# A change to a kernel

A Trainium2 kernel in Tile for eight cores. Each change is traced through the code before it is run; then its result is given, and at the end why.

## The inputs

From the reference program:

~~~python
kernel_name = 'mk_adaln_d1_jaxref_r4_17a8f1'
_drawn_inputs = setup_float32
def setup_float32(seed: int=0):
    np.random.seed(seed)
    _w = jnp.asarray
    def _L0_attn_setup():
        import jax, jax.numpy as jnp
        import numpy as np
        B, S, D_MODEL, D_K = (4, 512, 256, 1)
        D_QKV = D_MODEL * D_K
        MASK_NEG = -9000000000000000.0
        def _scaled_dot_product_attention(q, k, v):
            d_k = k.shape[-1]
            scores = jnp.einsum('bqd,bkd->bqk', q, k) / jnp.sqrt(jnp.float32(d_k))
            scores = jnp.triu(scores, k=0)
            scores = jnp.where(scores == 0, MASK_NEG, scores)
            attn = jax.nn.softmax(scores, axis=-1)
            return jnp.einsum('bqk,bkd->bqd', attn, v)
        key = jax.random.key(0)
        kx, kw = jax.random.split(key)
        x = jax.random.normal(kx, (B, S, D_MODEL), dtype=jnp.float32)
        W = jax.random.normal(kw, (D_MODEL, 3 * D_QKV), dtype=jnp.float32) * (1.0 / np.sqrt(D_MODEL))
        return {'x': x, 'W': W}
    _L0_attn_in = _L0_attn_setup()
    def _L0_ffn_setup():
        import jax, jax.numpy as jnp
        import numpy as np
        TOP_K = 2
        key = jax.random.key(0)
        k1, k2, k3, k4, k5 = jax.random.split(key, 5)
        B, S, D, F, E = (2, 256, 256, 512, 8)
        return {'x': jax.random.normal(k1, (B, S, D), dtype=jnp.float32), 'router_kernel_DE': jax.random.normal(k2, (D, E), dtype=jnp.float32) * 0.02, 'kernel_gating_EDF': jax.random.normal(k3, (E, D, F), dtype=jnp.float32) * 0.02, 'kernel_up_EDF': jax.random.normal(k4, (E, D, F), dtype=jnp.float32) * 0.02, 'kernel_down_EFD': jax.random.normal(k5, (E, F, D), dtype=jnp.float32) * 0.02}
    _L0_ffn_in = _L0_ffn_setup()
    _L0_c = _w((lambda *s: np.random.randn(*s).astype(np.float32) * 0.05)(4, 256))
    _L0_wmod = _w((lambda *s: np.random.randn(*s).astype(np.float32) * 0.05)(256, 6 * 256) * 256 ** (-0.5))
    _d = {'L0_attn_x': _L0_attn_in['x'], 'L0_attn_W': _L0_attn_in['W'], 'L0_ffn_router_kernel_DE': _L0_ffn_in['router_kernel_DE'], 'L0_ffn_kernel_gating_EDF': _L0_ffn_in['kernel_gating_EDF'], 'L0_ffn_kernel_up_EDF': _L0_ffn_in['kernel_up_EDF'], 'L0_ffn_kernel_down_EFD': _L0_ffn_in['kernel_down_EFD'], 'L0_c': _L0_c, 'L0_wmod': _L0_wmod}
    _x0 = _d['L0_attn_x']
    _d['L0_attn_x'] = jax.random.normal(jax.random.fold_in(jax.random.key(0), 1), (4, 1024, 256), dtype=_x0.dtype)
    del _x0
    return _d
def setup_float32(seed=0):
    import zlib
    import numpy as np
    out = dict(_drawn_inputs(seed))
    spreads = {}
    factors = {'L0_ffn_router_kernel_DE': 8.0,
     'L0_ffn_kernel_gating_EDF': 8.0,
     'L0_ffn_kernel_up_EDF': 8.0,
     'L0_ffn_kernel_down_EFD': 8.0}
    for name, (base, spread) in spreads.items():
        noise = np.random.default_rng([zlib.crc32(name.encode()), seed]).standard_normal(out[name].shape)
        drawn = base * np.exp(spread * noise) if base else spread * noise
        out[name] = jnp.asarray(drawn.astype(out[name].dtype))
    for name, factor in factors.items():
        out[name] = (out[name] * factor).astype(out[name].dtype)
    return out
def setup_inputs():
    return {k: jnp.asarray(v).astype(jnp.bfloat16) for k, v in setup_float32(0).items()}
~~~

## The kernel

This version passes the check below.

~~~python
import concourse.bass as bass
import concourse.tile as tile
from concourse import mybir
from concourse.masks import make_identity
BF = mybir.dt.bfloat16
F32 = mybir.dt.float32
U32 = mybir.dt.uint32
ALU = mybir.AluOpType
ACT = mybir.ActivationFunctionType
AX = mybir.AxisListType
NEG = -9.0e15
CAP = 96
def input_shard_spec():
    return {
        "L0_attn_x": (("core_a", "core_b"), None, None),
        "L0_c": (("core_a", "core_b"), None),
    }
def kernel(tc, ins, outs):
    nc = tc.nc
    x = ins["L0_attn_x"]
    W = ins["L0_attn_W"]
    R = ins["L0_ffn_router_kernel_DE"]
    Kg = ins["L0_ffn_kernel_gating_EDF"]
    Ku = ins["L0_ffn_kernel_up_EDF"]
    Kd = ins["L0_ffn_kernel_down_EFD"]
    cin = ins["L0_c"]
    Wm = ins["L0_wmod"]
    out = outs[0]
    pid = nc.partition_id()
    half = pid % 2
    ET = mybir.EngineType
    with (
        tc.sbuf_pool(name="const", bufs=1) as cp,
        tc.sbuf_pool(name="work", bufs=2) as wp,
        tc.psum_pool(name="ps", bufs=4) as pp,
        tc.psum_pool(name="ps2", bufs=2) as pp2,
    ):
        xk = cp.tile([128, 4, 2, 256], BF, name="xk")
        xv = x[0].rearrange("(t p two) d -> p t two d", p=128, two=2)
        cT = cp.tile([128, 2], BF, name="cT")
        Wmt = cp.tile([128, 2, 1536], BF, name="Wmt")
        Wmv = Wm.rearrange("(t p) f -> p t f", p=128)
        Wt = cp.tile([128, 2, 768], BF, name="Wt")
        Wv_ = W.rearrange("(t p) f -> p t f", p=128)
        nc.sync.dma_start(out=xk[:, 2:4], in_=xv[:, 2:4])
        with nc.allow_non_contiguous_dma(reason="small column load"):
            nc.scalar.dma_start(out=cT[:], in_=cin[0].rearrange("(t p) -> p t", p=128))
        nc.sync.dma_start(out=Wt[:, :, 0:512], in_=Wv_[:, :, 0:512])
        nc.sync.dma_start(out=Wmt[:, :, 0:512], in_=Wmv[:, :, 0:512])
        nc.sync.dma_start(out=xk[:, 0:2], in_=xv[:, 0:2])
        nc.sync.dma_start(out=Wmt[:, :, 512:768], in_=Wmv[:, :, 512:768])
        nc.sync.dma_start(out=Wt[:, :, 512:768], in_=Wv_[:, :, 512:768])
        nc.sync.dma_start(out=Wmt[:, :, 768:1536], in_=Wmv[:, :, 768:1536])
        Rt = cp.tile([128, 2, 8], BF, name="Rt")
        nc.sync.dma_start(out=Rt[:], in_=R.rearrange("(t p) e -> p t e", p=128))
        Kgt = cp.tile([128, 8, 2, 512], BF, name="Kgt")
        Kut = cp.tile([128, 8, 2, 512], BF, name="Kut")
        Kdt = cp.tile([128, 8, 4, 256], BF, name="Kdt")
        for e in range(8):
            nc.sync.dma_start(out=Kgt[:, e], in_=Kg[e].rearrange("(t p) f -> p t f", p=128))
            nc.sync.dma_start(out=Kut[:, e], in_=Ku[e].rearrange("(t p) f -> p t f", p=128))
            nc.sync.dma_start(out=Kdt[:, e], in_=Kd[e].rearrange("(t p) f -> p t f", p=128))
        nc.scalar.preload_act_table_set("natural_log_exp_and_others")
        wz = cp.tile([128, 512], BF, name="wz")
        nc.vector.memset(wz[:], 0.0)
        eps = cp.tile([128, 1], F32, name="eps")
        nc.vector.memset(eps[:], 1e-5)
        ident = cp.tile([128, 128], BF, name="ident")
        make_identity(nc, ident[:])
        tri = cp.tile([128, 130], BF, name="tri")
        nc.gpsimd.memset(tri[:], 0.0)
        nc.gpsimd.affine_select(
            out=tri[:], in_=tri[:], pattern=[[1, 130]], compare_op=ALU.is_ge,
            fill=NEG, base=-1, channel_multiplier=-1,
        )
        identf = cp.tile([128, 128], F32, name="identf")
        make_identity(nc, identf[:])
        cumL = cp.tile([128, 128], BF, name="cumL")
        nc.gpsimd.memset(cumL[:], 1.0)
        nc.gpsimd.affine_select(
            out=cumL[:], in_=cumL[:], pattern=[[1, 128]], compare_op=ALU.is_gt,
            fill=0.0, base=0, channel_multiplier=-1,
        )
        onesb = cp.tile([128, 128], BF, name="onesb")
        nc.gpsimd.memset(onesb[:], 1.0)
        io8 = cp.tile([128, 8], F32, name="io8")
        nc.gpsimd.iota(io8[:], pattern=[[1, 8]], base=0, channel_multiplier=0, allow_small_or_imprecise_dtypes=True)
        ioS = cp.tile([128, CAP], BF, name="ioS")
        nc.gpsimd.iota(ioS[:], pattern=[[1, CAP]], base=1, channel_multiplier=0, allow_small_or_imprecise_dtypes=True)
        nhalf = cp.tile([128, 8], F32, name="nhalf")
        nc.gpsimd.memset(nhalf[:], -0.5)
        ecst = cp.tile([128, 16], F32, name="ecst")
        nc.gpsimd.memset(ecst[:], 2.718281828459045)
        sc = cp.tile([128, 2], F32, name="sc")
        scb = cp.tile([128, 2], BF, name="scb")
        scB = cp.tile([128, 2, 128], BF, name="scB")
        modc = cp.tile([128, 8], F32, name="modc")
        SA, CA, SB, CB = 0, 2, 4, 6
        def mod_pe(gs):
            ps = pp.tile([128, 512], F32, name="modc_ps", tag="mm")
            for m, g in enumerate(gs):
                for dt in range(2):
                    for kt in range(2):
                        nc.tensor.matmul(
                            ps[:, m * 2 + dt : m * 2 + dt + 1],
                            lhsT=Wmt[:, kt, g * 256 + dt * 128 : g * 256 + dt * 128 + 128],
                            rhs=scb[:, kt : kt + 1], start=(kt == 0), stop=(kt == 1),
                        )
            return ps
        st1 = cp.tile([128, 4, 6], F32, name="st1")
        rs1 = cp.tile([128, 4, 2], F32, name="rs1")
        n1 = cp.tile([128, 4, 2, 256], BF, name="n1")
        nT = cp.tile([128, 2, 4, 256], BF, name="nT")
        def bn1(t):
            nc.vector.bn_stats(out=st1[:, t], in_=xk[:, t].rearrange("p j d -> p d j"))
        def rstd1(t0):
            sv6 = st1[:, t0 : t0 + 2].rearrange("p t (j k) -> p t j k", k=3)
            nc.scalar.activation(out=rs1[:, t0 : t0 + 2], in_=sv6[:, :, :, 2], func=ACT.Ln, bias=eps[:], scale=1.0 / 256)
            nc.scalar.activation(out=rs1[:, t0 : t0 + 2], in_=rs1[:, t0 : t0 + 2], func=ACT.Exp, scale=-0.5)
        def norm1(t, eng=None):
            for j in range(2):
                (eng or nc.vector).tensor_scalar(out=n1[:, t, j], in0=xk[:, t, j], scalar1=st1[:, t, 3 * j + 1 : 3 * j + 2],
                                        scalar2=rs1[:, t, j : j + 1], op0=ALU.subtract, op1=ALU.mult)
        def nT_pe(g):
            tps = []
            for dt in range(2):
                tp = pp.tile([128, 512], BF, name="tp", tag="mm")
                for jj in range(4):
                    nc.tensor.transpose(tp[:, jj * 128 : jj * 128 + 128],
                                        n1[:, 2 * g + jj // 2, jj % 2, dt * 128 : dt * 128 + 128], ident[:])
                tps.append(tp)
            return tps
        def nT_ev(g, tps):
            for dt in range(2):
                dst = nT[:, dt, 2 * g : 2 * g + 2].rearrange("p a b -> p (a b)")
                if dt == 0:
                    nc.scalar.copy(out=dst, in_=tps[dt][:])
                else:
                    nc.vector.tensor_copy(out=dst, in_=tps[dt][:])
        wT = cp.tile([128, 2, 2, 256], BF, name="wT")
        cas = cp.tile([128, 2], F32, name="cas")
        sab = cp.tile([128, 2], BF, name="sab")
        M1 = cp.tile([128, 2, 256], BF, name="M1")
        q0 = cp.tile([128, 2], BF, name="q0")
        g0c = cp.tile([128, 2], F32, name="g0c")
        GT = cp.tile([128, 2, 4, 128], BF, name="GT")
        mask = cp.tile([128, 256], BF, name="mask")
        def G_pe(g):
            gps = []
            for d2 in range(2):
                gp = pp.tile([128, 512], F32, name="gps", tag="mm")
                for d1 in range(2):
                    nc.tensor.matmul(gp[:, 0:256], lhsT=M1[:, d1, d2 * 128 : d2 * 128 + 128],
                                     rhs=nT[:, d1, 2 * g : 2 * g + 2, bass.ds(half * 128, 128)],
                                     start=(d1 == 0), stop=(d1 == 1))
                gps.append(gp)
            return gps
        def G_ev(g, gps):
            for d2 in range(2):
                dst = GT[:, d2, 2 * g : 2 * g + 2].rearrange("p a b -> p (a b)")
                src = gps[d2][:, 0:256]
                if d2 == 0:
                    nc.scalar.activation(out=dst, in_=src, func=ACT.Identity, scale=modc[:, CA + d2 : CA + d2 + 1],
                                         bias=g0c[:, d2 : d2 + 1])
                else:
                    nc.vector.tensor_scalar(out=dst, in0=src, scalar1=modc[:, CA + d2 : CA + d2 + 1],
                                            scalar2=g0c[:, d2 : d2 + 1], op0=ALU.mult, op1=ALU.add)
        gab = cp.tile([128, 512], F32, name="gab")
        gw = cp.tile([128, 256], F32, name="gw")
        gsv = cp.tile([128, 512], F32, name="gsv")
        gbr = cp.tile([128, 256], F32, name="gbr")
        def gate_pe(g):
            gp = pp.tile([128, 512], F32, name="gp", tag="mm")
            for kt in range(2):
                nc.tensor.matmul(gp[:, 0:256], lhsT=scB[:, kt], rhs=Wmt[:, kt, g * 256 : g * 256 + 256],
                                 start=(kt == 0), stop=(kt == 1))
            if g == 2:
                for dt in range(2):
                    nc.tensor.matmul(gp[:, 256:512], lhsT=saB[:, dt], rhs=Wt[:, dt, 512:768],
                                     start=(dt == 0), stop=(dt == 1))
                nc.scalar.copy(out=gsv[:], in_=gp[:])
                return gsv
            nc.scalar.copy(out=gbr[:], in_=gp[:, 0:256])
            return gbr
        def gate_ev(k, gp, part=None):
            dst = gab[:, k * 256 : k * 256 + 256]
            if part in (None, 0):
                nc.vector.tensor_scalar(out=gw[:], in0=gp[:, 0:256], scalar1=0.0, scalar2=-1.0e30, op0=ALU.is_lt,
                                        op1=ALU.mult)
            if part in (None, 1):
                nc.vector.scalar_tensor_tensor(out=gw[:], in0=gp[:, 0:256], scalar=0.25, in1=gw[:], op0=ALU.max, op1=ALU.add)
            if part in (None, 2):
                nc.vector.scalar_tensor_tensor(out=dst, in0=gp[:, 0:256], scalar=-0.25, in1=gw[:], op0=ALU.min, op1=ALU.max)
        Wv = cp.tile([128, 2, 256], BF, name="Wv")
        sv = cp.tile([128, 256], F32, name="sv")
        xr = cp.tile([128, 4, 256], F32, name="xr")
        saB = cp.tile([128, 2, 128], BF, name="saB")
        Rf = cp.tile([128, 2, 8], F32, name="Rf")
        Rc = cp.tile([128, 2, 8], F32, name="Rc")
        bR = cp.tile([128, 8], F32, name="bR")
        sbB = cp.tile([128, 2, 128], F32, name="sbB")
        o256 = cp.tile([128, 128], F32, name="o256")
        nc.gpsimd.memset(o256[:], 1.0 / 256.0)
        def sv_ev(sv_ps):
            nc.vector.tensor_tensor(out=sv[:], in0=sv_ps[:, 256:512], in1=gab[:, 0:256], op=ALU.mult)
            for t in (2, 3, 0, 1):
                nc.gpsimd.tensor_tensor(out=xr[:, t], in0=xk[:, t, bass.ds(half, 1), :].squeeze(1), in1=sv[:], op=ALU.add)
        def Wv_ev():
            for dt in range(2):
                nc.vector.scalar_tensor_tensor(out=Wv[:, dt], in0=Wt[:, dt, 512:768], scalar=modc[:, CA + dt : CA + dt + 1],
                                               in1=gab[:, 0:256], op0=ALU.mult, op1=ALU.mult)
        def router_pool():
            nc.gpsimd.tensor_copy(out=Rf[:], in_=Rt[:])
            nc.gpsimd.tensor_tensor(out=Rc[:], in0=Rf[:], in1=modc[:, CB : CB + 2].unsqueeze(2).to_broadcast([128, 2, 8]),
                                    op=ALU.mult)
            nc.gpsimd.tensor_copy(out=sbB[:], in_=modc[:, SB : SB + 2].unsqueeze(2).to_broadcast([128, 2, 128]))
        def router_pe():
            r_ps = pp.tile([128, 512], F32, name="r_ps", tag="mm")
            for dt in range(2):
                nc.tensor.matmul(r_ps[:, 0:8], lhsT=o256[:], rhs=Rc[:, dt], start=(dt == 0), stop=(dt == 1))
            for dt in range(2):
                nc.tensor.matmul(r_ps[:, 8:16], lhsT=sbB[:, dt], rhs=Rf[:, dt], start=(dt == 0), stop=(dt == 1))
            return r_ps
        def router_ev(r_ps):
            nc.vector.tensor_tensor(out=Rc[:], in0=Rc[:], in1=r_ps[:, 0:8].unsqueeze(1).to_broadcast([128, 2, 8]),
                                    op=ALU.subtract)
            nc.vector.tensor_copy(out=bR[:], in_=r_ps[:, 8:16])
        PT = cp.tile([128, 8, 512], BF, name="PT")
        rsum = cp.tile([128, 4], F32, name="rsum")
        x2 = cp.tile([128, 4, 256], F32, name="x2")
        UT = cp.tile([128, 2, 512], BF, name="UT")
        nTf = nT[:].rearrange("p a t k -> p a (t k)")
        def S_pe(t):
            nk = 1024 - 256 * t
            S = pp2.tile([128, 1024], F32, name="S", tag="S")
            for c0 in range(0, nk, 512):
                cw = min(512, nk - c0)
                for kt in range(2):
                    nc.tensor.matmul(S[:, c0 : c0 + cw], lhsT=GT[:, kt, t],
                                     rhs=nTf[:, kt, 256 * t + c0 : 256 * t + c0 + cw],
                                     start=(kt == 0), stop=(kt == 1 and c0 > 0))
                if c0 == 0:
                    nc.tensor.matmul(S[:, 0:256], lhsT=ident[:], rhs=mask[:], start=False, stop=True)
            return S
        def S_max(t, S):
            nk = 1024 - 256 * t
            nm = wp.tile([128, 1], F32, name="nm", bufs=4)
            nc.vector.tensor_reduce(out=nm[:], in_=S[:, 0:nk], axis=AX.X, op=ALU.max, negate=True)
            return nm
        def S_exp(t, S, nm):
            nk = 1024 - 256 * t
            P = wp.tile([128, 1024], BF, name="P")
            sm = wp.tile([128, 1], F32, name="sm", bufs=4)
            nc.scalar.activation(out=P[:, 0:nk], in_=S[:, 0:nk], func=ACT.Exp, bias=nm[:], scale=1.0, accum_out=sm[:])
            return P, sm
        def PT_pe(t, P, j0):
            nk = 1024 - 256 * t
            jn = min(4, nk // 128 - j0)
            tp = pp.tile([128, 512], BF, name="tpP", tag="mm")
            for jj in range(jn):
                nc.tensor.transpose(tp[:, jj * 128 : jj * 128 + 128], P[:, (j0 + jj) * 128 : (j0 + jj) * 128 + 128], ident[:])
            return tp, jn
        def PT_ev(t, j0, r, eng):
            tp, jn = r
            o = PT[:, 2 * t + j0 : 2 * t + j0 + jn, t * 128 : t * 128 + 128]
            i = tp[:, 0 : jn * 128].rearrange("p (a b) -> p a b", b=128)
            if eng == "v":
                nc.vector.tensor_copy(out=o, in_=i)
            else:
                nc.scalar.copy(out=o, in_=i)
        def rsum_ev(t, sm):
            nc.vector.reciprocal(rsum[:, t : t + 1], sm[:])
        def U_pe(g):
            ups = []
            js = [j for j in range(7, 4 * g + 1, -1)] + [4 * g + 1, 4 * g]
            for dt in range(2):
                up = pp.tile([128, 512], F32, name="ups", tag="mm")
                for i, j in enumerate(js):
                    w = 256 if j >= 4 * g + 2 else 128
                    nc.tensor.matmul(up[:, 0:w], lhsT=n1[:, j // 2, j % 2, dt * 128 : dt * 128 + 128],
                                     rhs=PT[:, j, 256 * g : 256 * g + w], start=(i == 0), stop=(i == len(js) - 1))
                ups.append(up)
            return ups
        def U_ev(g, ups):
            for dt in range(2):
                nc.scalar.copy(out=UT[:, dt, 256 * g : 256 * g + 256], in_=ups[dt][:, 0:256])
        def O_pe(g):
            ops = pp.tile([128, 512], F32, name="ops", tag="mm")
            for i in range(2):
                t = 2 * g + i
                for dt in range(2):
                    nc.tensor.matmul(ops[:, i * 256 : i * 256 + 256], lhsT=UT[:, dt, t * 128 : t * 128 + 128],
                                     rhs=Wv[:, dt], start=(dt == 0), stop=(dt == 1))
            return ops
        def O_ev(g, ops):
            for i in range(2):
                t = 2 * g + i
                nc.vector.scalar_tensor_tensor(out=x2[:, t], in0=ops[:, i * 256 : i * 256 + 256],
                                               scalar=rsum[:, t : t + 1], in1=xr[:, t], op0=ALU.mult, op1=ALU.add)
        st = {}
        def route(g, on_act):
            x2g = x2[:, 2 * g : 2 * g + 2]
            xT = cp.tile([128, 2, 256], F32, name=f"xT_{g}")
            tps = []
            for dt in range(2):
                tp = pp.tile([128, 512], F32, name="tp2", tag="mm")
                for i in range(2):
                    nc.tensor.transpose(tp[:, i * 128 : i * 128 + 128], x2[:, 2 * g + i, dt * 128 : dt * 128 + 128], identf[:])
                tps.append(tp)
            s6 = cp.tile([128, 6], F32, name=f"s6_{g}")
            nc.vector.bn_stats(out=s6[:], in_=x2g.rearrange("p j d -> p d j"))
            rs = cp.tile([128, 2], F32, name=f"rs_{g}")
            var = s6[:].rearrange("p (j k) -> p j k", k=3)[:, :, 2]
            if not on_act:
                nc.vector.tensor_scalar(out=rs[:], in0=var, scalar1=1.0 / 256, scalar2=1e-5, op0=ALU.mult, op1=ALU.add)
                nc.gpsimd.tensor_tensor(out=rs[:], in0=rs[:], in1=nhalf[:, 0:2], op=ALU.pow)
            nc.scalar.copy(out=xT[:, 0], in_=tps[0][:, 0:256])
            nc.vector.tensor_copy(out=xT[:, 1], in_=tps[1][:, 0:256])
            if on_act:
                nc.scalar.activation(out=rs[:], in_=var, func=ACT.Ln, bias=eps[:], scale=1.0 / 256)
                nc.scalar.activation(out=rs[:], in_=rs[:], func=ACT.Exp, scale=-0.5)
            n2b = cp.tile([128, 2, 256], BF, name=f"n2b_{g}")
            for i in range(2):
                nc.gpsimd.tensor_scalar(out=n2b[:, i], in0=x2[:, 2 * g + i], scalar1=s6[:, 3 * i + 1 : 3 * i + 2],
                                        scalar2=rs[:, i : i + 1], op0=ALU.subtract, op1=ALU.mult)
            yield 0
            lg_ps = pp.tile([128, 512], F32, name="lg_ps", tag="mm")
            for i in range(2):
                for dt in range(2):
                    nc.tensor.matmul(lg_ps[:, i * 8 : i * 8 + 8], lhsT=xT[:, dt, i * 128 : i * 128 + 128], rhs=Rc[:, dt],
                                     start=(dt == 0), stop=(dt == 1))
            lg = cp.tile([128, 2, 8], F32, name=f"lg_{g}")
            mx = cp.tile([128, 2, 8], F32, name=f"mx_{g}")
            ix = cp.tile([128, 2, 8], U32, name=f"ix_{g}")
            for i in range(2):
                nc.vector.scalar_tensor_tensor(out=lg[:, i], in0=lg_ps[:, i * 8 : i * 8 + 8], scalar=rs[:, i : i + 1],
                                               in1=bR[:], op0=ALU.mult, op1=ALU.add)
            for i in range(2):
                nc.vector.max(out=mx[:, i], in_=lg[:, i])
            dl = cp.tile([128, 2, 8], F32, name=f"dl_{g}")
            nc.vector.tensor_tensor(out=dl[:], in0=mx[:], in1=mx[:, :, 0:1].to_broadcast([128, 2, 8]), op=ALU.subtract)
            pe = cp.tile([128, 2, 8], F32, name=f"pe_{g}")
            if on_act:
                nc.scalar.activation(out=pe[:], in_=dl[:], func=ACT.Exp)
            else:
                nc.gpsimd.tensor_tensor(out=pe[:].rearrange("p a b -> p (a b)"), in0=ecst[:],
                                        in1=dl[:].rearrange("p a b -> p (a b)"), op=ALU.pow)
            for i in range(2):
                nc.vector.max_index(out=ix[:, i], in_max=mx[:, i], in_values=lg[:, i])
            oh = cp.tile([128, 2, 2, 8], BF, name=f"oh_{g}")
            nc.vector.tensor_tensor(out=oh[:], in0=io8[:].unsqueeze(1).unsqueeze(1).to_broadcast([128, 2, 2, 8]),
                                    in1=ix[:, :, 0:2].unsqueeze(3).to_broadcast([128, 2, 2, 8]), op=ALU.is_equal)
            mk = cp.tile([128, 2, 8], BF, name=f"mk_{g}")
            nc.vector.tensor_tensor(out=mk[:], in0=oh[:, :, 0], in1=oh[:, :, 1], op=ALU.add)
            def weights1():
                dp = cp.tile([128, 2], F32, name=f"dp_{g}")
                ps = cp.tile([128, 2], F32, name=f"ps_{g}")
                nc.vector.tensor_reduce(out=ps[:], in_=pe[:], axis=AX.X, op=ALU.add)
                nc.vector.reciprocal(ps[:], ps[:])
                nc.vector.tensor_tensor(out=dp[:], in0=pe[:, :, 1], in1=pe[:, :, 0], op=ALU.subtract)
                nc.vector.tensor_tensor(out=dp[:], in0=dp[:], in1=ps[:], op=ALU.mult)
                if on_act:
                    nc.scalar.activation(out=dp[:], in_=dp[:], func=ACT.Exp)
                else:
                    nc.gpsimd.tensor_tensor(out=dp[:], in0=ecst[:, 0:2], in1=dp[:], op=ALU.pow)
                return dp, ps
            if on_act:
                dp, ps = weights1()
            yield 1
            pos = pp.tile([128, 512], F32, name="pos", tag="mm")
            nc.tensor.matmul(pos[:, 0:8], lhsT=cumL[:], rhs=mk[:, 0], start=True, stop=True)
            nc.tensor.matmul(pos[:, 8:16], lhsT=onesb[:], rhs=mk[:, 0], start=True, stop=False)
            nc.tensor.matmul(pos[:, 8:16], lhsT=cumL[:], rhs=mk[:, 1], start=False, stop=True)
            selv = cp.tile([128, 2, 8, 2], BF, name=f"selv_{g}")
            nc.vector.scalar_tensor_tensor(out=selv[:].rearrange("p a b c -> p (a b) c"),
                                           in0=pos[:, 0:16].unsqueeze(2).to_broadcast([128, 16, 2]), scalar=1.0,
                                           in1=mk[:].rearrange("p a b -> p (a b)").unsqueeze(2).to_broadcast([128, 16, 2]),
                                           op0=ALU.add, op1=ALU.mult)
            sel = cp.tile([128, 2, 8, CAP], BF, name=f"sel_{g}")
            def mk_sel(eh):
                for i in range(2):
                    nc.vector.tensor_tensor(
                        out=sel[:, i, 4 * eh : 4 * eh + 4].rearrange("p e (s two) -> p e s two", two=2),
                        in0=ioS[:].rearrange("p (s two) -> p s two", two=2).unsqueeze(1).to_broadcast([128, 4, CAP // 2, 2]),
                        in1=selv[:, i, 4 * eh : 4 * eh + 4].unsqueeze(2).to_broadcast([128, 4, CAP // 2, 2]), op=ALU.is_equal)
            mk_sel(0)
            mk_sel(1)
            yield 2
            XT = cp.tile([128, 2, 8, CAP], BF, name=f"XT_{g}")
            st[g] = [XT, None, None]
            for eh in range(2):
                if eh == 1:
                    yield 2.5
                for dt in range(2):
                    xp = pp.tile([128, 512], F32, name="xp", tag="mm")
                    for i in range(2):
                        nc.tensor.matmul(xp[:, 0 : 4 * CAP], lhsT=n2b[:, i, dt * 128 : dt * 128 + 128],
                                         rhs=sel[:, i, 4 * eh : 4 * eh + 4],
                                         start=(i == 0), stop=(i == 1))
                    dst = XT[:, dt, 4 * eh : 4 * eh + 4].rearrange("p a b -> p (a b)")
                    if dt == 0:
                        nc.scalar.activation(out=dst, in_=xp[:, 0 : 4 * CAP], func=ACT.Identity,
                                             scale=modc[:, CB + dt : CB + dt + 1], bias=modc[:, SB + dt : SB + dt + 1])
                    else:
                        nc.vector.tensor_scalar(out=dst, in0=xp[:, 0 : 4 * CAP], scalar1=modc[:, CB + dt : CB + dt + 1],
                                                scalar2=modc[:, SB + dt : SB + dt + 1], op0=ALU.mult, op1=ALU.add)
            yield 3
            if not on_act:
                dp, ps = weights1()
            w12 = cp.tile([128, 2, 2], F32, name=f"w12_{g}")
            nc.vector.tensor_scalar_add(ps[:], dp[:], 1.0)
            nc.vector.reciprocal(w12[:, :, 0], ps[:])
            nc.vector.tensor_tensor(out=w12[:, :, 1], in0=w12[:, :, 0], in1=dp[:], op=ALU.mult)
            wt = cp.tile([128, 2, 8], BF, name=f"wt_{g}")
            wv = cp.tile([128, 2, 2, 8], F32, name=f"wv_{g}")
            nc.vector.tensor_tensor(out=wv[:], in0=oh[:], in1=w12[:].unsqueeze(3).to_broadcast([128, 2, 2, 8]), op=ALU.mult)
            nc.vector.tensor_tensor(out=wt[:], in0=wv[:, :, 0], in1=wv[:, :, 1], op=ALU.add)
            yield 4
            sT = cp.tile([CAP, 8, 2, 128], BF, name=f"sT_{g}")
            st[g][1] = sT
            for eq in range(2):
                tp = pp.tile([CAP, 4, 2, 128], BF, name="tpS", tag="mm")
                for e in range(4):
                    for i in range(2):
                        nc.tensor.transpose(tp[:, e, i], sel[:, i, 4 * eq + e], ident[:])
                nc.vector.tensor_copy(out=sT[:, 4 * eq : 4 * eq + 4], in_=tp[:])
                yield 5 + eq
            ws_ps = pp.tile([128, 512], F32, name="ws_ps", tag="mm")
            for e in range(8):
                for i in range(2):
                    nc.tensor.matmul(ws_ps[0:CAP, e : e + 1], lhsT=sel[:, i, e], rhs=wt[:, i, e : e + 1],
                                     start=(i == 0), stop=(i == 1))
            ws = cp.tile([CAP, 8], F32, name=f"ws_{g}")
            nc.vector.tensor_copy(out=ws[:], in_=ws_ps[0:CAP, 0:8])
            st[g][2] = ws
            yield 7
        ob = cp.tile([128, 2, 2, 256], BF, name="ob")
        accs = {}
        def up_proj(g, e):
            XT = st[g][0]
            gu = pp2.tile([128, 2, 512], F32, name="gu", tag="S")
            for m, K in ((0, Kgt), (1, Kut)):
                for f in range(4):
                    for dt in range(2):
                        nc.tensor.matmul(gu[:, m, f * CAP : f * CAP + CAP], lhsT=K[:, e, dt, f * 128 : f * 128 + 128],
                                         rhs=XT[:, dt, e], start=(dt == 0), stop=(dt == 1))
            sg = wp.tile([128, 4 * CAP], BF, name="sg", bufs=3)
            nc.scalar.activation(out=sg[:], in_=gu[:, 0, 0 : 4 * CAP], func=ACT.Silu)
            fu = wp.tile([128, 4, CAP], BF, name="fu", bufs=3)
            nc.vector.tensor_tensor(out=fu[:].rearrange("p a b -> p (a b)"), in0=sg[:], in1=gu[:, 1, 0 : 4 * CAP], op=ALU.mult)
            return fu
        def down_proj(g, e, fu):
            ws = st[g][2]
            yp = pp.tile([128, 512], F32, name="yp", tag="mm")
            for f in range(4):
                nc.tensor.matmul(yp[0:CAP, 0:256], lhsT=fu[:, f], rhs=Kdt[:, e, f], start=(f == 0), stop=(f == 3))
            ys = wp.tile([CAP, 256], BF, name="ys", bufs=3)
            if g == 1:
                nc.scalar.activation(out=ys[:], in_=yp[0:CAP, 0:256], func=ACT.Copy, scale=ws[:, e : e + 1])
                return ys
            nc.vector.scalar_tensor_tensor(out=ys[:], in0=yp[0:CAP, 0:256], scalar=ws[:, e : e + 1],
                                           in1=gab[0:CAP, 256:512], op0=ALU.mult, op1=ALU.mult)
            return ys
        def scatter(g, e, ys):
            sT = st[g][1]
            if e == 0:
                accs[g] = pp.tile([128, 512], F32, name="acc", tag="mm")
            acc = accs[g]
            for i in range(2):
                nc.tensor.matmul(acc[:, i * 256 : i * 256 + 256], lhsT=sT[:, e, i], rhs=ys[:],
                                 start=(e == 0 and i == 0), stop=(e == 7 and i == 1), skip_group_check=True)
        every = [cp.tile([128, 8, 512], BF, name=f"every{g}") for g in range(2)]
        fw = cp.tile([128, 512], F32, name="fw")
        def finish_group(g):
            src = accs[g]
            if g == 1:
                nc.vector.tensor_tensor(out=fw[:].rearrange("p (a b) -> p a b", a=2),
                                        in0=src[:].rearrange("p (a b) -> p a b", a=2),
                                        in1=gab[:, 256:512].unsqueeze(1).to_broadcast([128, 2, 256]), op=ALU.mult)
                src = fw
            nc.vector.tensor_tensor(out=ob[:, g].rearrange("p a b -> p (a b)"), in0=src[:],
                                    in1=x2[:, 2 * g : 2 * g + 2].rearrange("p a b -> p (a b)"), op=ALU.add)
        def send(g):
            with tc.collective(replica_groups=[list(range(8))], shared_outs=[every[g][:]], sems=1) as cc:
                (recv,) = cc.sems
                inc = cc.remote_dma_broadcast_einops(
                    every[g][:], ob[:, g].rearrange("p a b -> p (a b)"), remote_sem=recv, repeat="R p f -> S p R f")
                cc.wait_inc(recv, inc, acquire=[every[g][:]])
            for b in range(4):
                ov = out[b].rearrange("(t r two) d -> r two t d", r=128, two=2)
                for hh in range(2):
                    eng = nc.sync if hh == 0 or g == 1 else nc.scalar
                    eng.dma_start(out=ov[:, hh, 2 * g : 2 * g + 2],
                                  in_=every[g][:, 2 * b + hh].rearrange("p (t d) -> p t d", t=2))
        def spin(n, cols=512, dyn=False):
            spt = pp.tile([128, 512], F32, name="spin", tag="mm")
            for k in range(n):
                nc.tensor.matmul(spt[:, 0:cols], lhsT=wz[:, 0:128], rhs=wz[:, 0:cols], start=True, stop=True)
                if dyn and k == 2:
                    nc.tensor.matmul(spt[:, 0:128], lhsT=wz[:, 0:128], rhs=wz[:, bass.ds(half * 128, 128)],
                                     start=True, stop=True)
        with tc.manual_schedule(engines={ET.PE, ET.DVE, ET.Activation, ET.Pool}):
            early = cp.tile([128, 1], BF, name="early")
            nc.vector.tensor_copy(out=early[:], in_=wz[:, bass.ds(half, 1)])
            spin(6, dyn=True)
            wpss = []
            for w in range(2):
                wps = pp.tile([128, 512], BF, name="wps", tag="mm")
                for ft in range(2):
                    for dt in range(2):
                        nc.tensor.transpose(
                            wps[:, ft * 256 + dt * 128 : ft * 256 + dt * 128 + 128],
                            Wt[:, dt, w * 256 + ft * 128 : w * 256 + ft * 128 + 128], ident[:],
                        )
                wpss.append(wps)
            nc.scalar.activation(out=sc[:], in_=cT[:], func=ACT.Exp, scale=-1.0)
            bn1(3)
            nc.vector.tensor_scalar_add(sc[:], sc[:], 1.0)
            bn1(2)
            nc.vector.reciprocal(sc[:], sc[:])
            nc.vector.tensor_tensor(out=scb[:], in0=sc[:], in1=cT[:], op=ALU.mult)
            rstd1(2)
            nc.vector.tensor_copy(out=wT[:, 0].rearrange("p a b -> p (a b)"), in_=wpss[0][:])
            norm1(3)
            nc.scalar.copy(out=wT[:, 1].rearrange("p a b -> p (a b)"), in_=wpss[1][:])
            norm1(2)
            nc.gpsimd.tensor_copy(out=scB[:], in_=scb[:].unsqueeze(2).to_broadcast([128, 2, 128]))
            nc.gpsimd.tensor_copy(out=mask[:, 0:128], in_=tri[:, bass.ds(1 - half, 128)])
            nc.gpsimd.tensor_copy(out=mask[:, 128:256], in_=tri[:, 1:129])
            mps = mod_pe((0, 1))
            spin(1)
            bn1(1)
            nc.scalar.activation(out=cas[:], in_=mps[:, 2:4], func=ACT.Copy, scale=1.0 / 16.0, bias=1.0 / 16.0)
            nc.scalar.activation(out=modc[:, 2:4], in_=mps[:, 2:4], func=ACT.Copy, bias=1.0)
            nc.scalar.copy(out=sab[:], in_=mps[:, 0:2])
            M_ps = pp.tile([128, 512], F32, name="M_ps", tag="mm")
            for dt in range(2):
                for ft in range(2):
                    nc.tensor.matmul(
                        M_ps[:, dt * 256 : dt * 256 + 256],
                        lhsT=wT[:, 0, ft, dt * 128 : dt * 128 + 128], rhs=wT[:, 1, ft, :],
                        start=(ft == 0), stop=(ft == 1),
                    )
            q_ps = pp.tile([128, 512], F32, name="q_ps", tag="mm")
            for ft in range(2):
                for dt in range(2):
                    nc.tensor.matmul(q_ps[:, ft : ft + 1], lhsT=Wt[:, dt, ft * 128 : ft * 128 + 128], rhs=sab[:, dt : dt + 1],
                                     start=(dt == 0), stop=(dt == 1))
            tps = nT_pe(1)
            nc.scalar.mul(q0[:], q_ps[:, 0:2], 1.0 / 16.0)
            for dt in range(2):
                nc.scalar.activation(out=M1[:, dt], in_=M_ps[:, dt * 256 : dt * 256 + 256], func=ACT.Copy,
                                     scale=cas[:, dt : dt + 1])
            for dt in range(2):
                nc.vector.tensor_copy(out=nT[:, dt, 2:4].rearrange("p a b -> p (a b)"), in_=tps[dt][:])
            for d2 in range(2):
                for ft in range(2):
                    nc.tensor.matmul(q_ps[:, 8 + d2 : 9 + d2], lhsT=wT[:, 1, ft, d2 * 128 : d2 * 128 + 128],
                                     rhs=q0[:, ft : ft + 1], start=(ft == 0), stop=(ft == 1))
            nc.vector.tensor_tensor(out=g0c[:], in0=q_ps[:, 8:10], in1=modc[:, CA : CA + 2], op=ALU.mult)
            nc.gpsimd.tensor_copy(out=saB[:], in_=sab[:].unsqueeze(2).to_broadcast([128, 2, 128]))
            bn1(0)
            spin(1)
            gps1 = G_pe(1)
            G_ev(1, gps1)
            rstd1(0)
            gp = gate_pe(2)
            mps = mod_pe((3, 4))
            nc.scalar.activation(out=modc[:, CB : CB + 2], in_=mps[:, 2:4], func=ACT.Copy, bias=1.0)
            nc.scalar.copy(out=modc[:, SB : SB + 2], in_=mps[:, 0:2])
            S3 = S_pe(3)
            S2 = S_pe(2)
            router_pool()
            norm1(0, nc.gpsimd)
            norm1(1)
            nm3 = S_max(3, S3)
            P3, sm3 = S_exp(3, S3, nm3)
            gate_ev(0, gp, 0)
            nm2 = S_max(2, S2)
            P2, sm2 = S_exp(2, S2, nm2)
            gate_ev(0, gp, 1)
            spin(1)
            pt3 = PT_pe(3, P3, 0)
            PT_ev(3, 0, pt3, "v")
            gate_ev(0, gp, 2)
            rps = router_pe()
            sv_ev(gp)
            pt2 = PT_pe(2, P2, 0)
            router_ev(rps)
            PT_ev(2, 0, pt2, "v")
            spin(1)
            ups1 = U_pe(1)
            Wv_ev()
            tps = nT_pe(0)
            U_ev(1, ups1)
            rsum_ev(3, sm3)
            rsum_ev(2, sm2)
            ops1 = O_pe(1)
            nT_ev(0, tps)
            gps0 = G_pe(0)
            O_ev(1, ops1)
            G_ev(0, gps0)
            r1 = route(1, True)
            next(r1)
            S1 = S_pe(1)
            nm1 = S_max(1, S1)
            P1, sm1 = S_exp(1, S1, nm1)
            next(r1)
            S0 = S_pe(0)
            nm0 = S_max(0, S0)
            pa = PT_pe(1, P1, 0)
            PT_ev(1, 0, pa, "a")
            P0, sm0 = S_exp(0, S0, nm0)
            next(r1)
            spin(1)
            pb = PT_pe(1, P1, 4)
            spin(3)
            next(r1)
            PT_ev(1, 4, pb, "v")
            next(r1)
            rsum_ev(1, sm1)
            rsum_ev(0, sm0)
            next(r1)
            next(r1)
            tasks = [(g, e) for g in (1, 0) for e in range(8)]
            fus, yss = {}, {}
            r0 = route(0, False)
            hold = {}
            def side(s):
                if s == 0:
                    next(r1)
                elif s == 1:
                    p = PT_pe(0, P0, 0)
                    PT_ev(0, 0, p, "v")
                    p = PT_pe(0, P0, 4)
                    PT_ev(0, 4, p, "a")
                elif s == 2:
                    hold["u"] = U_pe(0)
                    U_ev(0, hold["u"])
                elif s == 3:
                    O_ev(0, O_pe(0))
                elif s in (4, 5):
                    next(r0)
                elif s == 6:
                    next(r0)
                    next(r0)
                elif s == 7:
                    next(r0)
                elif s == 8:
                    gate_ev(1, gate_pe(5))
                    next(r0)
                    next(r0)
                    next(r0)
            for s in range(18):
                if s < 16:
                    fus[s] = up_proj(*tasks[s])
                if s == 1:
                    next(r1)
                if s == 9:
                    next(r0)
                if 1 <= s < 17:
                    yss[s - 1] = down_proj(*tasks[s - 1], fus.pop(s - 1))
                if s >= 2:
                    scatter(*tasks[s - 2], yss.pop(s - 2))
                if s == 9:
                    finish_group(1)
                side(s)
            finish_group(0)
        send(1)
        send(0)
~~~

## The check

Each version is built for the chip and then run in the instruction-level simulator with its race detector on. The run must end, and the outputs must be finite and agree with the reference within bounds. A version can fail by a data race, a semaphore race, a deadlock, NaN or inf, wrong values, a read of memory that it has not written, or a refusal by the build. The simulator fills memory that was never written with NaN and refuses most reads of bytes that still belong to an earlier tile. Tile gives a tile its slot at its first write; tiles of one tag take their slots in the order in which the code first writes them, while other ready work may be reordered; a deadlock over slots is found when the kernel is built. The race detector takes semaphore waits and drains, with what follows from them, as order. Queue order serves between TensorE's matmuls and transposes, except in the row-tile case below; on another engine it does not order a compute instruction's write after an earlier compute instruction's read, whatever the distance. It also counts as data races, when nothing orders them, two engines on one PSUM bank and 32-partition quadrant, reads included; two matmuls from different row tiles of one tiling mode into one bank and quadrant; and two Pool instructions in which different Q7 cores both read or both write the same 16 partitions, the cores being counted from each operand's start partition. A wait on an engine's compute instruction covers its earlier compute instructions. Most reads of SBUF or PSUM bytes last written under another tensor's name are refused, padding included.

## Change 1, to the kernel above

~~~diff
--- before.py
+++ after.py
@@ -298,6 +298,9 @@
                 nc.vector.scalar_tensor_tensor(out=x2[:, t], in0=ops[:, i * 256 : i * 256 + 256],
                                                scalar=rsum[:, t : t + 1], in1=xr[:, t], op0=ALU.mult, op1=ALU.add)
         st = {}
+        full = {}
+        cmax = cp.tile([128, 2], F32, name="cmax")
+        cflag = cp.tile([128, 1], mybir.dt.int32, name="cflag")
         def route(g, on_act):
             x2g = x2[:, 2 * g : 2 * g + 2]
             xT = cp.tile([128, 2, 256], F32, name=f"xT_{g}")
@@ -367,10 +370,13 @@
             if on_act:
                 dp, ps = weights1()
             yield 1
+            wt = cp.tile([128, 2, 8], BF, name=f"wt_{g}")
             pos = pp.tile([128, 512], F32, name="pos", tag="mm")
             nc.tensor.matmul(pos[:, 0:8], lhsT=cumL[:], rhs=mk[:, 0], start=True, stop=True)
             nc.tensor.matmul(pos[:, 8:16], lhsT=onesb[:], rhs=mk[:, 0], start=True, stop=False)
             nc.tensor.matmul(pos[:, 8:16], lhsT=cumL[:], rhs=mk[:, 1], start=False, stop=True)
+            for i in range(2):
+                nc.tensor.matmul(pos[:, 16:24], lhsT=onesb[:], rhs=mk[:, i], start=(i == 0), stop=(i == 1))
             selv = cp.tile([128, 2, 8, 2], BF, name=f"selv_{g}")
             nc.vector.scalar_tensor_tensor(out=selv[:].rearrange("p a b c -> p (a b) c"),
                                            in0=pos[:, 0:16].unsqueeze(2).to_broadcast([128, 16, 2]), scalar=1.0,
@@ -385,6 +391,8 @@
                         in1=selv[:, i, 4 * eh : 4 * eh + 4].unsqueeze(2).to_broadcast([128, 4, CAP // 2, 2]), op=ALU.is_equal)
             mk_sel(0)
             mk_sel(1)
+            nc.vector.tensor_reduce(out=cmax[:, g : g + 1], in_=pos[:, 16:24], axis=AX.X, op=ALU.max)
+            full[g] = (n2b, selv, wt)
             yield 2
             XT = cp.tile([128, 2, 8, CAP], BF, name=f"XT_{g}")
             st[g] = [XT, None, None]
@@ -411,7 +419,6 @@
             nc.vector.tensor_scalar_add(ps[:], dp[:], 1.0)
             nc.vector.reciprocal(w12[:, :, 0], ps[:])
             nc.vector.tensor_tensor(out=w12[:, :, 1], in0=w12[:, :, 0], in1=dp[:], op=ALU.mult)
-            wt = cp.tile([128, 2, 8], BF, name=f"wt_{g}")
             wv = cp.tile([128, 2, 2, 8], F32, name=f"wv_{g}")
             nc.vector.tensor_tensor(out=wv[:], in0=oh[:], in1=w12[:].unsqueeze(3).to_broadcast([128, 2, 2, 8]), op=ALU.mult)
             nc.vector.tensor_tensor(out=wt[:], in0=wv[:, :, 0], in1=wv[:, :, 1], op=ALU.add)
@@ -469,6 +476,47 @@
             for i in range(2):
                 nc.tensor.matmul(acc[:, i * 256 : i * 256 + 256], lhsT=sT[:, e, i], rhs=ys[:],
                                  start=(e == 0 and i == 0), stop=(e == 7 and i == 1), skip_group_check=True)
+        def overflow():
+            nc.vector.tensor_tensor(out=cflag[:], in0=cmax[:, 0:1], in1=cmax[:, 1:2], op=ALU.max)
+            most = nc.values_load(cflag[0:1, 0:1], engines=[ET.PE, ET.DVE, ET.Activation], min_val=0, max_val=256)
+            with tc.If(most > CAP, preferred_fallthrough_block=False):
+                hT = cp.tile([128, 2, 2, 256], BF, name="hT")
+                wr = cp.tile([128, 2, 2, 8], F32, name="wr")
+                sgo = cp.tile([128, 1024], BF, name="sgo")
+                fuo = cp.tile([128, 4, 256], BF, name="fuo")
+                yo = cp.tile([128, 256], F32, name="yo")
+                for g in range(2):
+                    n2b, selv, wt = full[g]
+                    for dt in range(2):
+                        tp = pp.tile([128, 512], BF, name="tpo", tag="mm")
+                        for i in range(2):
+                            nc.tensor.transpose(tp[:, i * 128 : i * 128 + 128], n2b[:, i, dt * 128 : dt * 128 + 128], ident[:])
+                        nc.vector.tensor_scalar(out=hT[:, dt, g], in0=tp[:, 0:256], scalar1=modc[:, CB + dt : CB + dt + 1],
+                                                scalar2=modc[:, SB + dt : SB + dt + 1], op0=ALU.mult, op1=ALU.add)
+                    nc.vector.scalar_tensor_tensor(out=wr[:, g], in0=selv[:, :, :, 0], scalar=float(CAP), in1=wt[:],
+                                                   op0=ALU.is_gt, op1=ALU.mult)
+                for g in range(2):
+                    for e in range(8):
+                        pg = []
+                        for K in (Kgt, Kut):
+                            po = pp2.tile([128, 1024], F32, name="po", tag="S")
+                            for f in range(4):
+                                for dt in range(2):
+                                    nc.tensor.matmul(po[:, f * 256 : f * 256 + 256], lhsT=K[:, e, dt, f * 128 : f * 128 + 128],
+                                                     rhs=hT[:, dt, g], start=(dt == 0), stop=(dt == 1))
+                            pg.append(po)
+                        nc.scalar.activation(out=sgo[:], in_=pg[0][:], func=ACT.Silu)
+                        nc.vector.tensor_tensor(out=fuo[:].rearrange("p a b -> p (a b)"), in0=sgo[:], in1=pg[1][:], op=ALU.mult)
+                        yp = pp.tile([128, 512], F32, name="ypo", tag="mm")
+                        for i in range(2):
+                            for f in range(4):
+                                nc.tensor.matmul(yp[:, i * 256 : i * 256 + 256], lhsT=fuo[:, f, i * 128 : i * 128 + 128],
+                                                 rhs=Kdt[:, e, f], start=(f == 0), stop=(f == 3))
+                        for i in range(2):
+                            nc.vector.scalar_tensor_tensor(out=yo[:], in0=yp[:, i * 256 : i * 256 + 256],
+                                                           scalar=wr[:, g, i, e : e + 1], in1=gab[:, 256:512],
+                                                           op0=ALU.mult, op1=ALU.mult)
+                            nc.vector.tensor_tensor(out=x2[:, 2 * g + i], in0=x2[:, 2 * g + i], in1=yo[:], op=ALU.add)
         every = [cp.tile([128, 8, 512], BF, name=f"every{g}") for g in range(2)]
         fw = cp.tile([128, 512], F32, name="fw")
         def finish_group(g):
@@ -663,6 +711,7 @@
                 if s >= 2:
                     scatter(*tasks[s - 2], yss.pop(s - 2))
                 if s == 9:
+                    overflow()
                     finish_group(1)
                 side(s)
             finish_group(0)
~~~

### Trace

1. The hunks, in order.
 - After `st = {}`: dict `full`, and SBUF tiles `cmax` [128,2] fp32 and `cflag` [128,1] int32, all in `cp`.
 - In `route` after `yield 1`: the `tile()` call of `wt_{g}` moves up, and two matmuls are added into `pos[:, 16:24]` (tag "mm", one bank).
 - After `mk_sel(1)`: a `tensor_reduce` of `pos[:, 16:24]` into `cmax[:, g]`, and `full[g] = (n2b, selv, wt)`.
 - After `yield 3`: the old `wt` allocation is removed.
 - New `overflow()`: `cflag`, a register load on three engines, a `tc.If`, five SBUF tiles, PSUM tags "mm" (`tpo`, `ypo`) and "S" (`po`), and a read-modify-write of `x2`.
 - Main loop: `overflow()` at s == 9, before `finish_group(1)`.

2. `wt` moved. Does anything read it before its write? The write remains `nc.vector.tensor_tensor(out=wt[:], in0=wv[:, :, 0], ...)` between `yield 3` and `yield 4`. The name `wt_{g}` is unique per g in a `bufs=1` pool, so no slot is shared. The earlier `tile()` call only makes the handle available to `full[g]`. Both `wt[:, i, e]` in `ws_ps` and `overflow` come later in the code.

3. The new count. `lhsT=onesb[:], rhs=mk[:, i], start=(i == 0), stop=(i == 1)` sums `mk` over 128 partitions and both i, giving every partition the number of choices per expert among 256 tokens. Each token's top two are distinct indices, so a count is at most 256.
 Does `start=True` on columns 16:24 harm columns 0:16? The Trainium skill states that the first matmul of a group clears the has_written bits over the bank and written quadrants, but not the data. The groups on 0:8 and 8:16 have already finished, so nothing accumulates there afterwards. The i = 1 matmul finds the bits of 16:24 set by i = 0 and adds. Operands are bf16 zeros and ones into fp32, so counts are exact.

4. The reduce on DVE reads `pos[:, 16:24]`, [128,8] fp32 in PSUM, into one fp32 column: a legal free-axis reduction with one PSUM input. `pos` now lives until after both `mk_sel` calls rather than until `selv`.
 Can the later release deadlock the four "mm" slots? For r1 the next mm tiles are `spin`, `pb`, `spin`, then `xp`. The first tile that could need the slot of `pos` is the fourth after it, `xp` with dt = 0, whose matmuls read `sel` from `mk_sel` anyway. DVE reaches the reduce through `selv` and `mk_sel`, waiting only on PE work already issued. For r0 at s = 6, `xp` follows directly, and again needs only work preceding it. No cycle.

5. Who has written what when `overflow()` is traced at s = 9?
 - r1 passes `yield 2` before the loop, so `cmax[:, 1]` and `full[1]` exist; its `wt` is written after `yield 3`, also before the loop.
 - r0: s = 4 reaches 0, s = 5 reaches 1, s = 6 reaches 2 and 2.5, s = 7 reaches 3, s = 8 reaches 4, 5 and 6, and the early `next(r0)` of s = 9 reaches 7. So `cmax[:, 0]`, `full[0]` and `wt_0` exist.
 - `gab[:, 256:512]` comes from `gate_ev(1, gate_pe(5))` at s = 8.
 - `x2` of group 0 is complete after `O_ev(0, ...)` at s = 3.
 Every source is written under its own name.

6. `cflag`: fp32 max of two columns, stored as int32 in SBUF. Values are integers up to 256, exact in fp32. `values_load(cflag[0:1, 0:1], ... max_val=256)` reads partition 0, written by the tensor op. DVE write then load by PE, DVE and ACT sequencers is a tracked tile dependency, so Tile gives the waits.

7. Which engines work inside the `If`? Transposes and matmuls are PE; `tensor_scalar`, `scalar_tensor_tensor` and `tensor_tensor` are DVE; Silu is ACT. The list `[ET.PE, ET.DVE, ET.Activation]` covers all three. No Pool operation and no DMA stands inside. Whether `tc.If` may stand within `manual_schedule` is not decided by any printed line. Tile schedules an `If` as one unit and owns its semaphores.

8. Slots inside the block. At s = 9 `scatter` handled `tasks[7]` = (1,7), with `stop` on its last matmul. `accs[1]` is still live for `finish_group(1)`, and `accs[0]` is first written at s = 10. Thus one "mm" slot is held and three circulate for `tpo` and `ypo`; each is consumed by DVE immediately after its matmuls.
 Tag "S": `gu` of task 9 was consumed by Silu and the multiply in `up_proj`. `po` is [128,1024] fp32, 4 KiB, the size of `S`; two are live per expert in two slots. The third `po` waits for `sgo`'s Silu of the first, which depends on no later tile. No deadlock.

9. PSUM rules for `po`: column groups of 256 within one bank, f = 0 complete before f = 1 starts, f = 2 and 3 in the second bank. Each matmul output stays in one bank. `ypo`: i = 0 finishes its four f before i = 1 starts. The `fuo` multiply has SBUF `sgo` and PSUM `pg[1]`, one PSUM input; `yo` has PSUM `yp` and SBUF `gab`. The transposes are bf16 in and bf16 out, 128 even columns. All operands start at partition 0.

10. If the branch is taken, are the values right? `selv` holds one-based position times mask, at most 256, exact in bf16. `is_gt 96` picks choices no row of `ioS` (1..96) matched; times `wt` gives their weights. `hT` repeats the scale and shift of `XT` over tokens. `K` and `Kdt` are indexed as in `up_proj` and `down_proj`; trip g = 0, e = 0 gives `yp` tokens 0..127 for i = 0, added into `x2[:, 0]`; the last, g = 1, e = 7, i = 1, adds into `x2[:, 3]`. The gate multiplies once in `yo`, and in the ordinary path it multiplies separately, so no double gate occurs. `x2` reaches the output once through `finish_group`. Earlier readers of `x2` (transposes, `bn_stats`, `n2b`) precede it; the Pool read for `n2b` is tracked.

11. If the branch is skipped, does anything read an unwritten tile? `hT`, `wr`, `sgo`, `fuo` and `yo` are used only inside the block. `x2` keeps its values, and `yp`, `acc` and `gu` after it are written before being read. New SBUF is 2048 + 128 + 2048 + 2048 + 1024 bytes plus the small flags, about 7 KiB; the three weight tiles take 48 KiB, `every` 16 KiB, and the rest brings the total near 175 KiB, below about 208 KiB.

12. Table state: Silu is already the function of `up_proj` around the block. The Trainium skill says the back end places a load before activations that need one, per block, so an added block cannot leave ACT with a missing set.

13. Weighing. No fault is found in order, slots, legality or arithmetic. The riskiest new access is the read-modify-write of `x2` under a runtime branch, closed by `overflow()` preceding `finish_group(1)` in the code and by tracked dependencies. The remaining doubt is the build's treatment of the `If` inside the manual schedule, over which no printed line speaks. The forecast is a pass.

Verdict before the run: it passes the check (chance of passing: 73 in 100).

### Result

The version deadlocked.

~~~text
concourse.bass_interp.DeadlockException: Deadlock detected!
Tile tpo_1084 (needed by I-1078, BassTileConditionalBlock from kernel.py::482) is waiting for a slot of tag 'mm' of pool 'ps' (bufs=4); only 1 of that tag's slots is held (by acc_693), but this control-flow block can't start until as many are free as its body uses.
If the tiles on a line above must be live at the same time, raise bufs= for their tag or give some of them another tag.
Core 0, ins I-1630, InstTensorTensor from kernel.py::525 deadlocked waiting for instruction I-1078, BassTileConditionalBlock from kernel.py::482 to start in instruction I-1630
Core 0, ins I-1631, InstTensorTensor from kernel.py::529 deadlocked waiting for instruction I-1627, InstTensorTensor from kernel.py::519 to complete in instruction I-1631
Core 0, ins I-1631, InstTensorTensor from kernel.py::529 deadlocked waiting for instruction I-1629, InstTensorTensor from kernel.py::519 to complete in instruction I-1631
Core 0, ins I-1631, InstTensorTensor from kernel.py::529 deadlocked waiting for instruction I-1630, InstTensorTensor from kernel.py::525 to complete in instruction I-1631
Core 0, ins I-1633, InstMatmult from kernel.py::452 deadlocked waiting for instruction I-1078, BassTileConditionalBlock from kernel.py::482 to start in instruction I-1633
Core 0, ins I-1633, InstMatmult from kernel.py::452 deadlocked waiting for instruction I-1607, InstMatmult from kernel.py::505 to start in instruction I-1633
Core 0, ins I-1634, InstMatmult from kernel.py::452 deadlocked waiting for instruction I-1633, InstMatmult from kernel.py::452 to start in instruction I-1634
Core 0, ins I-1634, InstMatmult from kernel.py::452 deadlocked waiting for instruction I-1607, InstMatmult from kernel.py::505 to start in instruction I-1634
Core 0, ins I-1635, InstMatmult from kernel.py::452 deadlocked waiting for instruction I-1634, InstMatmult from kernel.py::452 to start in instruction I-1635
Core 0, ins I-1635, InstMatmult from kernel.py::452 deadlo
~~~

## Trying a fix

The message says that `tpo_1084` needs an "mm" slot, that `acc_693` holds one of four, and that block I-1078 (line 482) cannot start until as many are free as its body uses. The body makes four `tpo` and sixteen `ypo` tiles, which likely rotate through all four slots. `accs[1]` is filled by scatters s = 2 to 9, and its last reader is `finish_group(1)`, traced after `overflow()`. So I-1630 (line 525) waits for the block and the block for its release: a cycle. The text is cut at I-1635. The added `overflow()` call under a live accumulator set it off. Moving it later would lose group 1's correction, so the body must use at most three slots: one `tpo` and one `ypo` tile, each reused. `po` uses both "S" slots, and no accumulator holds one.

~~~diff
--- before.py
+++ after.py
@@ -486,8 +486,9 @@
                 fuo = cp.tile([128, 4, 256], BF, name="fuo")
                 yo = cp.tile([128, 256], F32, name="yo")
+                tp = pp.tile([128, 512], BF, name="tpo", tag="mm")
+                yp = pp.tile([128, 512], F32, name="ypo", tag="mm")
                 for g in range(2):
                     n2b, selv, wt = full[g]
                     for dt in range(2):
-                        tp = pp.tile([128, 512], BF, name="tpo", tag="mm")
                         for i in range(2):
                             nc.tensor.transpose(tp[:, i * 128 : i * 128 + 128], n2b[:, i, dt * 128 : dt * 128 + 128], ident[:])
@@ -508,5 +509,4 @@
                         nc.scalar.activation(out=sgo[:], in_=pg[0][:], func=ACT.Silu)
                         nc.vector.tensor_tensor(out=fuo[:].rearrange("p a b -> p (a b)"), in0=sgo[:], in1=pg[1][:], op=ALU.mult)
-                        yp = pp.tile([128, 512], F32, name="ypo", tag="mm")
                         for i in range(2):
                             for f in range(4):
~~~

The body now has two "mm" tiles beside `acc`, so three of four slots are needed at most and the block can start before `finish_group(1)`. Reuse adds only write-after-read waits of PE on DVE, which Tile tracks; each `start=True` group overwrites the old data. Both "S" slots must be free, and task 9's `gu` is consumed before the block. The remaining risk is a fault hidden behind the deadlock, in the register load or the branch. Chance of passing: 80 in 100.

The patched version passed the check.

The run confirms that two "mm" tiles in the body let the block start beside `acc`. It does not show that the branch was taken, and the patched version was not run on a chip. The patch cures the fault for the check and keeps the whole change. It gives up rotation: transposes and `ypo` matmuls now wait for DVE's reads. Writing group 1's multiply into `fw` before `overflow()` would release `acc` instead, so "the body must use at most three slots" was too strong; that variant was not run.

## Why change 1 failed

The rule comes from the message: a control-flow block starts only when as many slots of a tag are free as its body uses. One of four slots was held and the block still could not start, so its body used all four. Before the change no block stood in the loop, so each tile waited for one slot alone, and `finish_group(1)` directly followed the last scatter into `accs[1]`. Its multiply reads `acc` and `gab` but not `x2`, so it needs no result of the block.

On a chip. The build stops while the instructions are being ordered, so no program exists and nothing reaches a chip.

On a chip. The build stops while the instructions are being ordered, so no program exists and nothing reaches a chip.

The trace in hindsight. Step 8 went wrong. It found the decisive fact, "one "mm" slot is held and three circulate for `tpo` and `ypo`", and then treated the body like straight code, in which three rotating slots would do. Step 7 had said "Tile schedules an `If` as one unit", but the consequence for slots was not drawn: the unit needs its slots free before it starts.

The printed code showed the held slot and the order, while the rule that a block needs its slots free before it starts is stated only by the message.

Step 13 left the doubt about "the `If` inside the manual schedule" as unspoken by any line. The patched version keeps the `If` there and passes, so the place alone was not the fault. Its "No fault is found in order, slots" repeats the error of step 8, and the order that it praised, `overflow()` before `finish_group(1)`, protects `x2` but also puts the release of `accs[1]` behind the block.

To carry over. When a change adds a control-flow block such as an `If`, count for each tag the slots that its body uses against those held at its start. Where the two together exceed `bufs`, see that enough of the held slots are released before the block (in a manual schedule, by instructions written before it), let the body reuse fewer tiles, or, where memory allows, raise `bufs` or give the body's tiles another tag.
